# A change to a kernel

A Trainium2 kernel in raw Bass. Each change is traced through the code before it is run; then its result is given, and at the end why.

## The inputs

From the reference program:

~~~python
kernel_name = 'mk_decoder_preln_d4_seqx_r8_79ee2e'
~~~

The reference program's inputs, by name, type and shape:

~~~text
x: float32 [16, 128, 256]
ctx_1024: float32 [16, 128, 128]
fside_BxSx2_0: float32 [16, 128, 2]
mask_BxS2_bf1: bool [16, 128]
L0_attn_q_w: float32 [256, 256]
L0_attn_q_b: float32 [256]
L0_attn_k_w: float32 [256, 256]
L0_attn_k_b: float32 [256]
L0_attn_v_w: float32 [256, 256]
L0_attn_v_b: float32 [256]
L0_attn_o_w: float32 [256, 256]
L0_attn_o_b: float32 [256]
L0_xattn_Wq: float32 [256, 256]
L0_xattn_Wkv: float32 [128, 512]
L0_xattn_Wout: float32 [256, 256]
L0_xattn_bout: float32 [256]
L0_ffn_lut: float32 [16]
L0_ffn_gate_idx: int32 [688, 256]
L0_ffn_up_idx: int32 [688, 256]
L0_ffn_down_idx: int32 [256, 688]
L1_attn_Wq: float32 [256, 256]
L1_attn_bq: float32 [256]
L1_attn_Wk: float32 [256, 64]
L1_attn_bk: float32 [64]
L1_attn_Wv: float32 [256, 64]
L1_attn_bv: float32 [64]
L1_attn_Wo: float32 [64, 256]
L1_attn_bo: float32 [256]
L1_xattn_Wq: float32 [256, 2048]
L1_xattn_Wk: float32 [128, 1024]
L1_xattn_Wv: float32 [128, 1024]
L1_xattn_Wo: float32 [2048, 256]
L1_ffn_router_w: float32 [32, 256]
L1_ffn_e_bias: float32 [32]
L1_ffn_W_gate: float32 [32, 256, 128]
L1_ffn_W_up: float32 [32, 256, 128]
L1_ffn_W_down: float32 [32, 128, 256]
L1_ffn_shared_gate: float32 [256, 256]
L1_ffn_shared_up: float32 [256, 256]
L1_ffn_shared_down: float32 [256, 256]
L2_attn_Wq: float32 [256, 256]
L2_attn_bq: float32 [256]
L2_attn_Wk: float32 [64, 256]
L2_attn_bk: float32 [64]
L2_attn_Wv: float32 [64, 256]
L2_attn_bv: float32 [64]
L2_attn_Wo: float32 [256, 256]
L2_attn_bo: float32 [256]
L2_attn_q_gain: float32 [16]
L2_xattn_Wq: float32 [256, 256]
L2_xattn_bq: float32 [256]
L2_xattn_Wk: float32 [128, 256]
L2_xattn_bk: float32 [256]
L2_xattn_Wv: float32 [128, 256]
L2_xattn_bv: float32 [256]
L2_xattn_Wkv_dca: float32 [128, 512]
L2_xattn_bkv_dca: float32 [512]
L2_xattn_qn_w: float32 [16]
L2_xattn_qn_b: float32 [16]
L2_xattn_kn_w: float32 [16]
L2_xattn_kn_b: float32 [16]
L2_xattn_kn_dca_w: float32 [16]
L2_xattn_kn_dca_b: float32 [16]
L2_xattn_Wo: float32 [256, 256]
L2_xattn_bo: float32 [256]
L2_ffn_w_router: float32 [256, 8]
L2_ffn_w1: float32 [8, 256, 176]
L2_ffn_w2: float32 [8, 176, 256]
L2_ffn_w3: float32 [8, 256, 176]
L2_ffn_ws1: float32 [256, 352]
L2_ffn_ws2: float32 [352, 256]
L2_ffn_ws3: float32 [256, 352]
L3_attn_w_qkv: float32 [6144, 256]
L3_attn_w_out: float32 [256, 2048]
L3_xattn_Wq: float32 [256, 2048]
L3_xattn_Wk: float32 [128, 2048]
L3_xattn_Wv: float32 [128, 2048]
L3_xattn_Wo: float32 [2048, 256]
L3_xattn_gq: float32 [128]
L3_xattn_gk: float32 [128]
L3_ffn_router_weight: float32 [16, 256]
L3_ffn_e_bias: float32 [16]
L3_ffn_w_up: float32 [16, 256, 128]
L3_ffn_w_down: float32 [16, 128, 256]
L3_ffn_shared_up: float32 [256, 512]
L3_ffn_shared_down: float32 [512, 256]
~~~

## The kernel

This version passes the check below. Parts that the changes do not touch are left out, as marked.

~~~python
from contextlib import ExitStack
import numpy as np
import concourse.bass as bass
from concourse import mybir
ALU = mybir.AluOpType
ACT = mybir.ActivationFunctionType
AX = mybir.AxisListType
F32 = mybir.dt.float32
BF16 = mybir.dt.bfloat16
F16 = mybir.dt.float16
I32 = mybir.dt.int32
P = 128
NB = 16
D = 256
# ... lines 15 to 22 left out
W_SCALE = 256.0
# ... lines 24 to 38 left out
    def sb(self, name, shape, dtype=F32):
        return self.stack.enter_context(self.nc.sbuf_tensor(f"{self.name}_{name}", shape, dtype))
# ... lines 41 to 50 left out
class Core:
    def __init__(self, nc, ctx, consts):
        self.nc = nc
        sb = lambda n, s, d=F32: ctx.enter_context(nc.sbuf_tensor(n, s, d))
# ... lines 55 to 63 left out
        self.bank = [ctx.enter_context(nc.psum_tensor(f"bank{i}", [P, 512], F32)) for i in range(8)]
# ... lines 65 to 79 left out
class SplitWeights:
# ... lines 81 to 97 left out
    def split(self, pool, k):
# ... lines 99 to 161 left out
def ffn_layer(nc, core, name, w_in, w_down, width, act, router=None, per=1, split_ahead=()):
# ... lines 163 to 167 left out
    with Layer(nc, name) as L:
        sb, sem = L.sb, L.sem
# ... lines 170 to 209 left out
        with nc.Block() as block:
# ... lines 211 to 309 left out
            def _(pool):
# ... lines 311 to 315 left out
                def split(n, i, u):
# ... lines 317 to 454 left out
            r["bias"] = L.sb("bias", [P, experts])
# ... lines 456 to 556 left out
def placed_experts_layer(nc, core, name, w_in, w_down, placed, experts, capacity, tables):
    G = 4
    K_UP, K_DOWN = 1, 2
    with Layer(nc, name) as L:
        sb, sem = L.sb, L.sem
# ... lines 562 to 576 left out
        back = sb("back", [capacity, G, NB * P], F16)
# ... lines 578 to 600 left out
        with nc.Block() as block:
# ... lines 602 to 620 left out
            def _(pe):
# ... lines 622 to 669 left out
                def slot(e, j, i):
                    if returns(e, j):
                        give_back(e)
                    new, mid, end = (item(e, k) for k in (0, K_UP, K_DOWN))
# ... lines 674 to 683 left out
            def _(dve):
# ... lines 685 to 721 left out
                def slot(e, j, i):
                    new, mid, end = (item(e, k) for k in (-1, K_UP, K_DOWN))
# ... lines 724 to 733 left out
            def _(act):
# ... lines 735 to 753 left out
                def slot(e, j, i):
# ... lines 755 to 759 left out
                    new, mid, end = (item(e, k) for k in (0, K_UP, K_DOWN))
# ... lines 761 to 782 left out
class Norm:
# ... lines 784 to 815 left out
    def normalise(self, dve, b):
        dve.wait_ge(self.rstd_ready, b + 1)
        dve.wait_ge(self.turned, nth(b - 1))
        self.nc.vector.tensor_scalar(self.xn[:, :], pick(self.core.x[:, :, :], b), self.mv[0][:, 0:1],
                                     self.rstd[:, 0:1], ALU.subtract, ALU.mult).then_inc(self.xn_ready, 1)
# ... lines 821 to 827 left out
    def keep(self, act, b, u, users):
# ... lines 829 to 831 left out
        if self.halves:
# ... lines 833 to 837 left out
            self.nc.scalar.copy(self.xnT[u][0][:, :, :], self.whole[:, :, :]).then_inc(self.hi_kept, 1)
# ... lines 839 to 841 left out
    def second_half(self, pool, b, u):
        pool.wait_ge(self.hi_kept, b + 1)
        self.nc.gpsimd.tensor_tensor(self.xnT[u][1][:, :, :], self.whole[:, :, :], self.xnT[u][0][:, :, :],
                                     ALU.subtract).then_inc(self.split, 1)
def wide_attention_layer(nc, core, name, weights, kv_heads, prep, scale, ctxT=None,
                         tables=None, mask=None):
    HC = 4
    NC = 4
    KC = kv_heads // NC
    K_PROJ, K_S, K_E, K_P, K_O = NC, NC + 1, NC + 2, NC + 3, NC + 4
    wq, wk, wv, wo = weights
    with Layer(nc, name) as L:
        sb, sem = L.sb, L.sem
        b_q, b_k, b_v, b_s, b_p, b_o, b_y, b_t = core.bank
# ... lines 856 to 887 left out
        (q_made, k_made, v_made, q_parts, k_parts, sq_ready, ss_ready, rr_ready, q_ready, k_ready, q_turned, turned,
         qT_kept, kT_kept, v_kept, s_made, d_ready, e_ready, sum_ready, p_ready, p_turned, pT_kept,
         o_made, oT_kept, y_made, y_added) = (sem(n) for n in (
# ... lines 891 to 895 left out
        with nc.Block() as block:
# ... lines 897 to 919 left out
            def _(pe):
# ... lines 921 to 932 left out
                def project_out(it):
                    b, u, c, f = it
                    pe.wait_ge(oT_kept, nth(f))
# ... lines 936 to 944 left out
                def turn_q(it, after_norm):
                    b, u, c, f = it
                    pe.wait_ge(q_ready, f + 1)
                    pe.wait_ge(kT_kept, nth(f - 1))
                    if after_norm is not None:
                        pe.wait_ge(norm.kept, nth(after_norm))
                    for j in range(HC):
                        last = nc.tensor.transpose(b_t[:, P * j:P * j + P], q_tok[:, P * j:P * j + P],
                                                   core.ident[:, :])
                    last.then_inc(q_turned, 1)
                def turn_k(it):
                    b, u, c, f = it
                    pe.wait_ge(k_ready, f + 1)
                    pe.wait_ge(qT_kept, nth(f))
                    for j in range(HC):
                        last = nc.tensor.transpose(b_t[:, P * j:P * j + P], k_tok[:, P * j:P * j + P],
                                                   core.ident[:, :])
                    last.then_inc(turned, 1)
                def heads_out(it):
                    b, u, c, f = it
                    pe.wait_ge(pT_kept, nth(f))
                    pe.wait_ge(v_kept, nth(f))
                    pe.wait_ge(oT_kept, nth(f - 1))
                    for j in range(HC):
                        at = P * (j * KC // HC)
                        last = nc.tensor.matmul(b_o[:, P * j:P * j + P], v[c][:, at:at + P],
                                                pT[:, P * j:P * j + P], start=True, stop=True)
                    last.then_inc(o_made, 1)
# ... lines 973 to 988 left out
                def project_q(it):
                    b, u, c, f = it
                    if c == 0:
                        pe.wait_ge(norm.split, b + 1)
# ... lines 993 to 1036 left out
                def project_v(it):
                    b, u, c, f = it
                    w = KC * P
                    pe.wait_ge(v_kept, nth(f - 1))
# ... lines 1041 to 1070 left out
            def _(dve):
# ... lines 1072 to 1085 left out
                def residual(it):
                    b, u, c, f = it
                    dve.wait_ge(y_made, b + 1)
                    xb = pick(core.x[:, :, :], b).rearrange("p a d -> p (a d)")
                    nc.vector.scalar_tensor_tensor(xb, b_y[:, 0:D], 1.0 / W_SCALE, xb, ALU.mult, ALU.add
                                                   ).then_inc(y_added, 1)
                def keep_o(it):
                    b, u, c, f = it
                    dve.wait_ge(o_hi, f + 1)
                    nc.vector.tensor_tensor(oT[c % 2][1][:, :], b_o[:, :], oT[c % 2][0][:, :], ALU.subtract
                                            ).then_inc(oT_kept, 1)
# ... lines 1097 to 1139 left out
                def slot(b, u, c):
                    proj, sc, ex, pr, ou = (behind(b, u, c, k, NC) for k in (K_PROJ, K_S, K_E, K_P, K_O))
                    ln = behind(b, u, c, 0, NC)
# ... lines 1143 to 1170 left out
            def _(act):
# ... lines 1172 to 1175 left out
                def keep_probs(it):
# ... lines 1177 to 1179 left out
                    nc.scalar.copy(pT[:, :], b_p[:, :]).then_inc(pT_kept, 1)
                def keep_o(it):
                    b, u, c, f = it
                    act.wait_ge(o_made, nth(f))
                    nc.scalar.copy(oT[c % 2][0][:, :], b_o[:, :]).then_inc(o_hi, 1)
                def keep_q(it, made, value):
# ... lines 1186 to 1192 left out
                    else:
                        nc.scalar.copy(qT[c % 2][:, :], bank[:, :]).then_inc(qT_kept, 1)
                def keep_k(it, made):
# ... lines 1196 to 1199 left out
                    nc.scalar.copy(kT[c % 2][:, :], bank[:, 0:KC * P]).then_inc(kT_kept, 1)
                def keep_v(it):
# ... lines 1202 to 1204 left out
                    if mask is not None:
                        if c == 0:
                            act.wait_ge(mask_set, b + 1)
                        nc.scalar.activation(v[c][:, :], b_v[:, 0:KC * P], ACT.Copy,
                                             scale=mcol_b[u][:, 0:1]).then_inc(v_kept, 1)
                    else:
                        nc.scalar.activation(v[c][:, :], b_v[:, 0:KC * P], ACT.Copy, scale=1.0 / W_SCALE
                                             ).then_inc(v_kept, 1)
                def exponentials(it):
                    b, u, c, f = it
                    act.wait_ge(d_ready, nth(f))
                    act.wait_ge(p_turned, nth(f - 2))
                    nc.scalar.activation(prob[c % 2][:, :], dif[c % 2][:, :], ACT.Exp, scale=scale
                                         ).then_inc(e_ready, 1)
# ... lines 1219 to 1226 left out
                def slot(b, u, c):
# ... lines 1228 to 1243 left out
                    if c == 2 and behind(b, u, c, 0, NC):
                        norm.keep(act, b, u, ((v_made, nth(NC * (b - 2) + NC - 1)),)
                                  if not (isinstance(b, int) and b < 2) else ())
                        if ctxT is not None:
                            act.wait_ge(ctx_in[u], 16 * (b // 2 + 1))
                            nc.scalar.copy(cT16[u][0][:, :], cT[u][:, :]).then_inc(ctx_hi, 1)
# ... lines 1250 to 1292 left out
def after(eng, sem, n):
    if n > 0:
        eng.wait_ge(sem, n)
SHIFT = 64.0
def small_attention_layer(nc, core, name, weights, loaded, kind, scale, tables, ctxT=None):
    HD = {"axial": 8}.get(kind, 16)
    H = {"axial": 32, "summed": 4}.get(kind, 16)
    SLOT = 4 * HD if kind == "axial" else 64
    R = 1 if kind == "summed" else 2
    NT = 4 * R
    UB = H // NT
# ... lines 1304 to 1306 left out
    split = kind == "split"
# ... lines 1308 to 1314 left out
    F = H * HD
# ... lines 1316 to 1318 left out
    rounds = R if split else 1
    GB = R * NB
    head = lambda g, u, j: 4 * (UB * (g % R) + u) + j
# ... lines 1322 to 1329 stand in the diff
    value_of = lambda s: batch_at(s + LEAD - 1)
    rotate_of = lambda s: batch_at(s + 4)
    key_of = lambda s: batch_at(s + 3)
# ... lines 1333 to 1341 stand in the diff
        taken = []
# ... lines 1343 to 1351 left out
        b_q = b_a if ctxT is not None else b_kv
# ... lines 1353 to 1379 left out
        consts = {n: sb(f"t_{n}", shape, dt) for n, (shape, dt, _) in tables.items()}
# ... lines 1381 to 1386 left out
        if kind == "axial":
            rots = [sb(f"rot{i}", [P, D]) for i in range(2)]
            sin_t, cos_t, turns = (sb(n, [P, NB, HD]) for n in ("sin_t", "cos_t", "turns"))
            whole, angles_ready = sb("whole", [P, NB, HD], I32), sem("angles_ready")
# ... lines 1391 to 1402 stand in the diff
        if split:
# ... lines 1404 to 1406 left out
        (var_ready, rstd_ready, xn_ready, xn16_ready, xn_turned, xnT_kept, biased) = (sem(n) for n in (
            "var_ready", "rstd_ready", "xn_ready", "xn16_ready", "xn_turned", "xnT_kept", "biased"))
        (q_made, kv_made, q_read, k_read, v_kept, ss_ready, rr_ready, q_ready, k_ready, zq_ready, zk_ready) = (
            sem(n) for n in ("q_made", "kv_made", "q_read", "k_read", "v_kept", "ss_ready", "rr_ready",
# ... lines 1411 to 1414 left out
        (o_made, o_read, o_ready, o16_ready, o_turned, oT_kept, y_made, y_added) = (sem(n) for n in (
# ... lines 1416 to 1419 left out
        with nc.Block() as block:
            @block.sync
            def _(sp):
# ... lines 1423 to 1428 left out
                if ctxT is not None:
                    sp.dma_start(cT[:, :, :], ctxT.rearrange("b p t -> p b t")).then_inc(c_in, 16)
# ... lines 1431 to 1440 left out
            def _(pe):
                def turn_norm(b):
# ... lines 1443 to 1454 left out
                def project(b):
                    if b == 0:
                        pe.wait_ge(w_ready, 1)
# ... lines 1458 to 1465 stand in the diff
                                                    start=(n + k == 0), stop=(n == 2 and k == KD - 1))
                    last.then_inc(q_made, 1)
# ... lines 1468 to 1474 stand in the diff
                                                    start=(n + k == 0), stop=(n == 2 and k == parts - 1))
                    last.then_inc(kv_made, 1)
                def turn_k(b):
                    pe.wait_ge(zk_ready, b + 1)
                    after(pe, qT_kept, b if R == 2 else b - 1)
                    after(pe, q2_kept, min(R * b - 2, GB))
                    if kind == "axial":
                        after(pe, q2_also, min(R * b - 2, GB))
                    z = zk[b % NZ][:, :, :].rearrange("p (t a) w -> p t (a w)", t=NTK)
                    for t in range(NTK):
                        last = nc.tensor.transpose(turned16[0:TW, P * t:P * t + P], z[:, t, :], core.ident16[:, :])
                    last.then_inc(k_turned, 1)
                def turn_q(b):
                    pe.wait_ge(zq_ready, b + 1)
                    pe.wait_ge(kT_kept, min(b + (1 if R == 2 else 2), NB))
                    after(pe, q2_kept, min(R * b - 1, GB))
                    if kind == "axial":
                        after(pe, q2_also, min(R * b - 1, GB))
                    z = zq[b % NZ][:, :, :].rearrange("p (t a) w -> p t (a w)", t=NT)
                    for t in range(NT):
                        last = nc.tensor.transpose(turned16[0:TW, P * t:P * t + P], z[:, t, :], core.ident16[:, :])
                    last.then_inc(q_turned, 1)
# ... lines 1497 to 1520 left out
                def turn_again(g):
# ... lines 1522 to 1532 left out
                def scores_by_key(g, u):
# ... lines 1534 to 1559 left out
                def heads_out(g, u):
                    f, b = UB * g + u, g // R
                    if u == 0:
                        if g % R == 0:
                            pe.wait_ge(v_kept, b + 1)
# ... lines 1565 to 1569 left out
                    for j in range(4):
                        h = head(g, u, j)
                        at = W * (h % (H // rounds))
                        hv = W * (h // 4 if kind == "grouped" else h)
                        last = nc.tensor.matmul(b_o[:, at:at + P], pT[f % 3][:, j, :], v_all[b % NV][:, hv:hv + P],
                                                start=True, stop=True)
                    last.then_inc(o_made, 1)
# ... lines 1577 to 1585 stand in the diff
                            last = nc.tensor.transpose(a16[0:FW, at:at + P], o16[:, i, FW * k:FW * k + FW],
                                                       core.ident16[:, :])
# ... lines 1588 to 1595 stand in the diff
                                                    start=(n + k == 0), stop=(n == 2 and k == NF - 1))
                    last.then_inc(y_made, 1)
                pe.wait_ge(tables_ready, 1)
# ... lines 1599 to 1632 stand in the diff
                    nc.vector.memset(t, 0.0)
                dve.drain().then_inc(cleared, 1)
                dve.wait_ge(tables_in, 16 * sum(len(t[2]) for t in tables.values()))
                if causal:
                    nc.vector.tensor_copy(ident_b[:, :], core.ident[:, :])
                    for to, n in ((mask_b, "causal"), (maskT_b, "causalT")):
                        nc.vector.tensor_copy(to[:, :, :], consts[n][:, :].unsqueeze(1).to_broadcast([P, 4, P]))
# ... lines 1640 to 1697 left out
                def normalise(b):
                    dve.wait_ge(rstd_ready, b + 1)
                    after(dve, xn16_ready, b)
                    nc.vector.tensor_scalar(xn[:, :], core.x[:, b, :], mv[:, 0:1], rstd[:, 0:1],
                                            ALU.subtract, ALU.mult).then_inc(xn_ready, 1)
                def lower_norm(b):
                    dve.wait_ge(xn_hi, b + 1)
                    nc.vector.tensor_tensor(xn16[b % 2][:, 1, :], xn[:, :], xn16[b % 2][:, 0, :], ALU.subtract
                                            ).then_inc(xn16_ready, 1)
                def axial(b, second):
# ... lines 1708 to 1713 left out
                    x = src.rearrange("p (h d) -> p h d", h=H)
                    r = rots[second][:, :].rearrange("p (h d) -> p h d", h=H)
                    nc.vector.tensor_tensor(tok[:, :, :], x, cs, ALU.mult)
                    for i in range(2):
                        sn = sin_t[:, b:b + 1, i::2].to_broadcast([P, H, HD // 2])
                        last = nc.vector.tensor_tensor(r[:, :, i::2], x[:, :, 1 - i::2], sn, ALU.mult)
# ... lines 1720 to 1736 stand in the diff
                    sn = consts["sin"][:, :].unsqueeze(1).to_broadcast([P, 8, 8])
                    turns_ = [rot[:, 64 * i:64 * i + 64].rearrange("p (h d) -> p h d", h=8) for i in range(4)]
# ... lines 1739 to 1745 left out
                    for i, (tok, ready) in enumerate(((q_tok[b % 2], q_ready), (k_tok[b % 2], k_ready))):
                        s = slice(4 * i, 4 * i + 4)
# ... lines 1748 to 1763 stand in the diff
                    nc.vector.tensor_reduce(ss[:, :], r, AX.X, ALU.add)
# ... lines 1765 to 1767 left out
                    nc.vector.tensor_tensor(a, x, consts["cos"][:, :].unsqueeze(1).to_broadcast([P, 20, HD]), ALU.mult)
# ... lines 1769 to 1775 left out
                def grouped_norm(b, a):
# ... lines 1777 to 1783 left out
                                            ).then_inc(q_ready, 1)
# ... lines 1785 to 1795 stand in the diff
                                                   ALU.mult, ALU.add).then_inc(q_read, 1)
                    dve.wait_ge(kv_made, b + 1)
                    kv = b_kv[:, :].rearrange("p (h a d) -> p h a d", h=H, a=2)
                    bias = consts["bias"][:, D:].rearrange("p (h a d) -> p h a d", h=H, a=2)
                    nc.vector.scalar_tensor_tensor(x[:, H:, :], kv[:, :, 0, :], 1.0 / W_SCALE, bias[:, :, 0, :],
                                                   ALU.mult, ALU.add)
                    after(dve, v_kept, b)
# ... lines 1803 to 1808 stand in the diff
                    dve.drain()
# ... lines 1810 to 1813 left out
                    wb = consts["affine_w"][:, :].rearrange("p (a d) -> p a d", a=2).unsqueeze(2).to_broadcast(
# ... lines 1815 to 1827 left out
                prepare = {"axial": axial, "summed": summed, "grouped": grouped, "split": layered}[kind]
# ... lines 1829 to 1863 left out
                def residual(b):
                    dve.wait_ge(y_made, b + 1)
                    dve.wait_ge(biased, b + 1)
                    nc.vector.scalar_tensor_tensor(core.x[:, b, :], b_a[:, 0:D], 1.0 / W_SCALE, core.x[:, b, :],
                                                   ALU.mult, ALU.add).then_inc(y_added, 1)
                def keep_also(g):
# ... lines 1870 to 1874 left out
                                                     turned16[rows, 0:4 * P].rearrange("p (j q) -> p j q", j=4))
# ... lines 1876 to 1909 stand in the diff
                    act.wait_ge(angles_ready, 2)
# ... lines 1911 to 1913 left out
                for key, w in wide_w.items():
                    nc.scalar.activation(w16[key][0][0:w.shape[0]], w, ACT.Copy, scale=W_SCALE).then_inc(w_hi, 1)
                def keep_norm(b):
                    act.wait_ge(xn_turned, b + 1)
                    after(act, q_made, b)
                    nc.scalar.copy(xnT16[:, :, :, :].rearrange("p i k t -> p (i k t)"), a16[:, 0:2 * D]
                                   ).then_inc(xnT_kept, 1)
                def keep_qT(b):
                    act.wait_ge(q_turned, b + 1)
                    after(act, s_made, UB * R * (b - 1))
                    nc.scalar.copy(qT[b % 2][0:TW, :, :].rearrange("p n t -> p (n t)"), turned16[0:TW, 0:P * NT]
                                   ).then_inc(qT_kept, 1)
                def keep_kT(b):
                    act.wait_ge(k_turned, b + 1)
                    after(act, st_made, UB * R * (b - NK + 1))
                    if kind != "summed" and b >= 2:
                        act.wait_ge(k_spread[b % 2], 16 * UB * (b // 2))
                    nc.scalar.copy(kT[b % NK][0:TW, :, :].rearrange("p n t -> p (n t)"), turned16[0:TW, 0:P * NTK]
                                   ).then_inc(kT_kept, 1)
# ... lines 1933 to 1944 left out
                def exponentials(g, u):
                    f = UB * g + u
                    act.wait_ge(st_made, f + 1)
                    after(act, o_made, f - 2)
                    nc.scalar.activation(pT[f % 3][:, :, :].rearrange("p h k -> p (h k)"), b_st[f % 2][:, :], ACT.Exp,
                                         scale=scale).then_inc(e_ready, 1)
                def keep_values(b):
                    after(act, o_made, UB * R * (b - NV + 1))
                    if kind == "axial":
                        act.wait_ge(k_read, b + 1)
                        nc.scalar.activation(v[b % NV][:, :, 0:HD], b_kv[:, D:2 * D].rearrange("p (h d) -> p h d", h=H),
# ... lines 1956 to 1962 stand in the diff
                        src = v_raw[:, :].rearrange("p (h d) -> p h d", h=H)
                        for a in range(parts):
                            at = (HD + 1) * a
                            last = nc.scalar.activation(v[b % NV][:, :, at:at + HD], src, ACT.Copy,
                                                        scale=consts["part"][:, a:a + 1])
                        last.then_inc(v_kept, 1)
                def keep_oT(b):
                    act.wait_ge(o_turned, b + 1)
                    after(act, y_made, b)
                    nc.scalar.copy(oT16[0:FW, :, :, :].rearrange("p i k t -> p (i k t)"), a16[0:FW, 0:2 * NF * P]
                                   ).then_inc(oT_kept, 1)
                def upper_norm(b):
                    act.wait_ge(xn_ready, b + 1)
                    after(act, xn_turned, b - 1)
                    nc.scalar.copy(xn16[b % 2][:, 0, :], xn[:, :]).then_inc(xn_hi, 1)
                def upper_q(b):
                    act.wait_ge(q_ready, b + 1)
                    after(act, q2_turned, R * (b - NZ + 1))
                    twice = zq[b % NZ][:, :, 0:4 * HD].rearrange("p h (a d) -> p h a d", d=HD)[:, :, 0:3:2, :]
                    nc.scalar.copy(twice, q_tok[b % 2][:, :, :].unsqueeze(2).to_broadcast([P, H, 2, HD])
                                   ).then_inc(q_hi, 1)
                def upper_k(b):
                    act.wait_ge(k_ready, b + 1)
                    after(act, k_turned, b - NZ + 1)
                    z, src = zk[b % NZ], k_tok[b % 2]
                    nc.scalar.copy(z[:, :, 0:2 * HD].rearrange("p h (a d) -> p h a d", d=HD),
                                   src[:, :, :].unsqueeze(2).to_broadcast([P, HK, 2, HD])).then_inc(k_hi, 1)
                def upper_out(b):
                    act.wait_ge(o_ready, b + 1)
                    after(act, o_turned, b)
                    nc.scalar.copy(o16[:, 0, :], o_tok[:, :, :].rearrange("p h d -> p (h d)")).then_inc(o_hi, 1)
# ... lines 1994 to 2024 stand in the diff
            def _(pool):
                for u in range(NZ):
                    nc.gpsimd.memset(zq[u][:, :, :], 0.0)
                    nc.gpsimd.memset(zk[u][:, :, :], 0.0)
                for u in range(NV):
# ... lines 2030 to 2056 left out
                def split_ctx(b):
# ... lines 2058 to 2068 left out
                def head_rsqrt(b):
                    pool.wait_ge(ss_ready, b + 1)
                    nc.gpsimd.tensor_tensor(rr[:, :], ss[:, :], core.minus_half[:, 0:n_rr], ALU.pow
                                            ).then_inc(rr_ready, 1)
# ... lines 2073 to 2084 left out
                    nc.gpsimd.tensor_tensor(o16[:, 1, :], o_tok[:, :, :].rearrange("p h d -> p (h d)"), o16[:, 0, :],
                                            ALU.subtract).then_inc(o16_ready, 1)
# ... lines 2087 to 2108 stand in the diff
        self.nc, self.cols = nc, indices.shape[1] // NB
# ... lines 2110 to 2144 left out
def linear_attention_layer(nc, core, name, weights, loaded, tables, look_up):
    H, HD, EPS = 16, 16, 1e-6
# ... lines 2147 to 2149 left out
    K_PROJ, K_KV, K_OUT, K_Y = 1, 2, 3, 4
    peeled = 3
    with Layer(nc, name) as L:
        sb, sem = L.sb, L.sem
# ... lines 2154 to 2156 left out
        raw, low, e = sb("raw", [P, 512]), sb("low", [P, 512]), sb("e", [P, 512])
# ... lines 2158 to 2162 left out
        consts = {n: sb(f"t_{n}", [P, w]) for n, (w, _) in tables.items()}
        tables_in, tables_done = sem("tables_in"), sem("tables_done")
        (qkv_made, low_ready, e_ready, feat_ready, turned, qT_kept, kv_made, kv_kept, o_made, o_kept,
         o_turned, oT_kept, y_made, y_kept) = (sem(n) for n in (
             "qkv_made", "low_ready", "e_ready", "feat_ready", "turned", "qT_kept", "kv_made", "kv_kept",
             "o_made", "o_kept", "o_turned", "oT_kept", "y_made", "y_kept"))
        with nc.Block() as block:
            @block.sync
            def _(sp):
                for n, (_, src) in tables.items():
                    sp.dma_start(consts[n][:, :], src).then_inc(tables_in, 16)
# ... lines 2174 to 2176 left out
            def _(pe):
# ... lines 2178 to 2181 left out
                def project(b, u):
                    pe.wait_ge(norm.kept, nth(b))
                    pe.wait_ge(feat_ready, nth(b - 1))
                    for bank, w, n in ((b_qk, wqk, 512), (b_v, wv, D)):
                        for k in range(KD):
                            last = nc.tensor.matmul(bank[:, 0:n], norm.xnT[u][:, k, :], w[:, k, :],
                                                    start=(k == 0), stop=(k == KD - 1))
                    last.then_inc(qkv_made, 1)
# ... lines 2190 to 2209 left out
                def turn_out(b, u):
                    pe.wait_ge(o_kept, nth(b))
                    pe.wait_ge(oT_kept, nth(b - 1))
                    for k in range(KD):
                        last = nc.tensor.transpose(b_ot[:, P * k:P * k + P], o_tok[:, P * k:P * k + P], core.ident[:, :])
                    last.then_inc(o_turned, 1)
                def project_out(b, u):
                    pe.wait_ge(oT_kept, nth(b))
                    pe.wait_ge(y_kept, nth(b - 1))
                    for k in range(KD):
                        last = nc.tensor.matmul(b_y[:, 0:D], oT[:, k, :], wo[:, k, :],
                                                start=(k == 0), stop=(k == KD - 1))
                    last.then_inc(y_made, 1)
                def slot(b, u, c):
                    pj, kvs, out, fin = (behind(b, u, c, k, 1) for k in (K_PROJ, K_KV, K_OUT, K_Y))
# ... lines 2225 to 2238 left out
            def _(dve):
# ... lines 2240 to 2244 left out
                def features(b, u, new):
# ... lines 2246 to 2248 left out
                    nc.vector.tensor_scalar(low[:, :], raw[:, :], 0.0, None, ALU.min).then_inc(low_ready, 1)
# ... lines 2250 to 2277 left out
                def residual(b, u):
                    dve.drain()
                    dve.wait_ge(y_made, nth(b))
                    xb = pick(core.x[:, :, :], b).rearrange("p a d -> p (a d)")
                    nc.vector.tensor_tensor(yb[:, :], b_y[:, 0:D], consts["out_bias"][:, :], ALU.add
                                            ).then_inc(y_kept, 1)
                    dve.drain()
                    nc.vector.tensor_tensor(xb, xb, yb[:, :], ALU.add)
                def slot(b, u, c):
                    pj, kvs, out, fin = (behind(b, u, c, k, 1) for k in (K_PROJ, K_KV, K_OUT, K_Y))
                    new = behind(b, u, c, 0, 1)
# ... lines 2289 to 2308 left out
            def _(act):
# ... lines 2310 to 2312 left out
                def slot(b, u, c):
                    pj, kvs, out, fin = (behind(b, u, c, k, 1) for k in (K_PROJ, K_KV, K_OUT, K_Y))
                    if fin:
                        act.wait_ge(o_turned, nth(fin[0]))
                        held(act, y_made, nth(fin[0] - 1))
                        nc.scalar.copy(oT[:, :, :].rearrange("p k t -> p (k t)"), b_ot[:, 0:D]).then_inc(oT_kept, 1)
# ... lines 2319 to 2325 left out
                    if pj:
                        act.wait_ge(low_ready, nth(pj[0]))
                        act.wait_ge(feat_ready, nth(pj[0] - 1))
# ... lines 2329 to 2431 left out
def program(nc, a, out, layers):
    with ExitStack() as ctx:
# ... lines 2434 to 2483 left out
        get = lambda n: ahead.get(n, ())
# ... lines 2485 to 2531 left out
~~~

## The check

Each version is built for the chip and then run in the instruction-level simulator with its race detector on. The run must end, and the outputs must be finite and agree with the reference within bounds. A version can fail by a data race, a semaphore race, a deadlock, NaN or inf, wrong values, a read of memory that it has not written, or a refusal by the build. The simulator fills memory that was never written with NaN and refuses most reads of bytes that still belong to an earlier tile.

## Change 1, to the kernel above

~~~diff
--- before.py
+++ after.py
@@ -1322,8 +1322,8 @@
     def batch_at(step):
         b, rest = divmod(step, R)
         return b if rest == 0 and 0 <= b < NB else None
-    LEAD = 6 if kind in ("grouped", "split") else 4
-    STEPS = range(-LEAD - 2, GB + 4)
+    LEAD = {"axial": 4, "summed": 5}.get(kind, 6)
+    STEPS = range(-LEAD - 2, GB + R + 3)
     weigh_of = lambda s: batch_at(s + LEAD + 2)
     norm_of = lambda s: batch_at(s + LEAD + 1)
     project_of = lambda s: batch_at(s + LEAD)
@@ -1333,9 +1333,11 @@
     split_of = lambda s: batch_at(s + 2)
     turn_of = lambda s: batch_at(s + 1)
     close_of = lambda s: batch_at(s - R - 1)
-    finish_of = lambda s: batch_at(s - R - 2)
-    NZ, NK, NV = (2, 2, LEAD // 2 + 1) if R == 2 else (3, 3, 5)
-    AHEAD = (LEAD + R + 2) // R
+    finish_of = lambda s: batch_at(s - 2 * R - 1)
+    add_of = lambda s: batch_at(s - 2 * R - 2)
+    NZ, NK, NV = (2, 3, LEAD // 2 + 1) if R == 2 else (3, 3, 5)
+    AHEAD = (LEAD + 2 * R + 1) // R
+    LATE = 0 if kind == "axial" else 1
     block_of = lambda s: s if 0 <= s < GB else None
     with Layer(nc, name) as L:
         sb, sem = L.sb, L.sem
@@ -1391,12 +1393,13 @@
         q_tok = [sb(f"q_tok{u}", [P, H, HD]) for u in range(2)]
         k_tok = [sb(f"k_tok{u}", [P, HK, HD]) for u in range(2)]
         if kind == "summed":
-            rot, raw, pair = sb("rot", [P, D]), sb("raw", [P, 384]), sb("pair", [P, 2, 4, 16])
+            rot, pair = sb("rot", [P, D]), sb("pair", [P, 2, 4, 16])
         if kind == "grouped":
-            rot, raw, turnd = sb("rot", [P, 320]), sb("raw", [P, 384]), sb("turnd", [P, 320])
+            rot, turnd = sb("rot", [P, 320]), sb("turnd", [P, 320])
         if split:
             rot, v_raw = sb("rot", [P, 512]), sb("v_raw", [P, D])
-            raws = [sb(f"raw{u}", [P, 512]) for u in range(2)]
+        if kind != "axial":
+            raws = [sb(f"raw{u}", [P, 512 if split else 384]) for u in range(2)]
         if kind in ("grouped", "split"):
             n_rr = 20 if kind == "grouped" else 32
             ss, rr = sb("ss", [P, n_rr]), sb("rr", [P, n_rr])
@@ -1458,8 +1461,6 @@
                     pe.wait_ge(xnT_kept, b + 1)
                     if ctxT is None:
                         after(pe, q_read, b)
-                    else:
-                        after(pe, oT_kept, b - AHEAD + 1)
                     for n, (i, j) in enumerate(HALVES):
                         for k in range(KD):
                             last = nc.tensor.matmul(b_q[:, 0:QW], xnT16[:, i, k, :], w16["q"][j][:, k, :],
@@ -1468,7 +1469,8 @@
                 def project_ctx(b):
                     pe.wait_ge(c_split, b + 1)
                     after(pe, k_read, b)
-                    after(pe, v_kept, b)
+                    if kind == "axial":
+                        after(pe, v_kept, b)
                     for n, (i, j) in enumerate(HALVES):
                         for k in range(parts):
                             last = nc.tensor.matmul(b_kv[:, :], c16[b % 2][:, k, i, :], w16["kv"][j][:, k, :],
@@ -1577,9 +1579,7 @@
                 def turn_out(b):
                     pe.wait_ge(o16_ready, b + 1)
                     after(pe, y_added, b)
-                    pe.wait_ge(xnT_kept, min(b + AHEAD + 1, NB))
-                    if ctxT is not None and b + AHEAD >= NB:
-                        pe.wait_ge(q_read, NB)
+                    pe.wait_ge(q_read if ctxT is not None else xnT_kept, min(b + AHEAD + 1, NB))
                     for i in range(2):
                         for k in range(NF):
                             at = P * (NF * i + k)
@@ -1588,8 +1588,6 @@
                     last.then_inc(o_turned, 1)
                 def project_out(b):
                     pe.wait_ge(oT_kept, b + 1)
-                    if ctxT is not None:
-                        pe.wait_ge(q_read, min(b + AHEAD + 1, NB))
                     for n, (i, j) in enumerate(HALVES):
                         for k in range(NF):
                             last = nc.tensor.matmul(b_a[:, 0:D], oT16[0:FW, i, k, :], w16["o"][j][0:FW, k, :],
@@ -1599,34 +1597,35 @@
                 for s in STEPS:
                     new, back = block_of(s), block_of(s - 1)
                     pj, kt, tn, fin = project_of(s), split_of(s), turn_of(s), finish_of(s)
-                    if new is not None:
-                        for u in range(min(2, UB)):
+                    for u in range(min(2, UB)):
+                        if new is not None:
                             scores(new, u)
+                    for u in range(min(2, UB)):
+                        if back is not None:
+                            scores_by_key(back, u)
+                    if kt is not None:
+                        turn_k(kt)
+                    if tn is not None:
+                        turn_q(tn)
                     if pj is not None:
-                        turn_norm(pj)
                         if ctxT is not None:
                             project_ctx(pj)
-                    if back is not None:
-                        scores_by_key(back, 0)
-                    if fin is not None:
-                        turn_out(fin)
+                        turn_norm(pj)
                     for u in range(UB):
-                        if back is not None and u + 1 < UB:
-                            scores_by_key(back, u + 1)
-                        if pj is not None and u == 0:
-                            project(pj)
-                        if kt is not None and u == UB // 4:
-                            turn_k(kt)
-                        if tn is not None and u == UB // 4:
-                            turn_q(tn)
+                        if fin is not None and u == UB // 2:
+                            turn_out(fin)
+                        if back is not None:
+                            heads_out(back, u)
                         if new is not None and u + 2 < UB:
                             scores(new, u + 2)
-                        if fin is not None and u == UB - 1:
-                            project_out(fin)
-                        if new is not None and u == UB - 1:
-                            turn_again(new)
-                        if back is not None:
-                            heads_out(back, u)
+                        if back is not None and u + 2 < UB:
+                            scores_by_key(back, u + 2)
+                    if new is not None:
+                        turn_again(new)
+                    if pj is not None:
+                        project(pj)
+                    if fin is not None:
+                        project_out(fin)
             @block.vector
             def _(dve):
                 for t in diagonal + (q2X if spread else []):
@@ -1720,17 +1719,18 @@
                     last.then_inc(read, 1)
                     dve.drain()
                     nc.vector.tensor_tensor(tok[:, :, :], tok[:, :, :], r, ALU.add).then_inc(ready, 1)
-                def summed(b, second):
-                    if second:
-                        return
+                def summed(b, stage):
+                    if stage == 1:
+                        return summed_turned(b)
                     dve.wait_ge(q_made, b + 1)
-                    after(dve, v_kept, b)
-                    nc.vector.scalar_tensor_tensor(raw[:, :], b_q[:, 0:384], 1.0 / W_SCALE, consts["bias"][:, :],
+                    after(dve, v_kept, b - 1)
+                    nc.vector.scalar_tensor_tensor(raws[b % 2][:, :], b_q[:, 0:384], 1.0 / W_SCALE, consts["bias"][:, :],
                                                    ALU.mult, ALU.add).then_inc(q_read, 1)
-                    dve.drain()
-                    nc.vector.tensor_reduce(pair[:, 0, :, :], raw[:, 0:D].rearrange("p (h g d) -> p h d g", h=4, g=4),
+                def summed_turned(b):
+                    dve.drain()
+                    nc.vector.tensor_reduce(pair[:, 0, :, :], raws[b % 2][:, 0:D].rearrange("p (h g d) -> p h d g", h=4, g=4),
                                             AX.X, ALU.add)
-                    nc.vector.tensor_copy(pair[:, 1, :, :], raw[:, D:D + 64].rearrange("p (h d) -> p h d", h=4))
+                    nc.vector.tensor_copy(pair[:, 1, :, :], raws[b % 2][:, D:D + 64].rearrange("p (h d) -> p h d", h=4))
                     dve.drain()
                     x = pair[:, :, :, :].rearrange("p a h d -> p (a h) d")
                     cs = consts["cos"][:, :].unsqueeze(1).to_broadcast([P, 8, 8])
@@ -1748,16 +1748,19 @@
                         nc.vector.tensor_tensor(tok[:, :, 0:8], turns_[0][:, s, :], turns_[1][:, s, :], ALU.subtract)
                         nc.vector.tensor_tensor(tok[:, :, 8:16], turns_[2][:, s, :], turns_[3][:, s, :], ALU.add)
                         dve.drain().then_inc(ready, 1)
-                def grouped(b, second):
+                def grouped(b, stage):
                     a = turnd[:, :].rearrange("p (h d) -> p h d", h=20)
-                    if second:
+                    if stage == 1:
+                        return grouped_squares(b, a)
+                    if stage == 2:
                         return grouped_norm(b, a)
                     dve.wait_ge(q_made, b + 1)
-                    after(dve, v_kept, b)
-                    nc.vector.scalar_tensor_tensor(raw[:, :], b_q[:, 0:384], 1.0 / W_SCALE, consts["bias"][:, :],
+                    after(dve, v_kept, b - 1)
+                    nc.vector.scalar_tensor_tensor(raws[b % 2][:, :], b_q[:, 0:384], 1.0 / W_SCALE, consts["bias"][:, :],
                                                    ALU.mult, ALU.add).then_inc(q_read, 1)
-                    dve.drain()
-                    x = raw[:, 0:320].rearrange("p (h d) -> p h d", h=20)
+                def grouped_squares(b, a):
+                    dve.drain()
+                    x = raws[b % 2][:, 0:320].rearrange("p (h d) -> p h d", h=20)
                     r = rot[:, :].rearrange("p (h d) -> p h d", h=20)
                     nc.vector.tensor_tensor(r, x, x, ALU.mult)
                     dve.drain()
@@ -1785,11 +1788,13 @@
                     nc.vector.tensor_tensor(k_tok[b % 2][:, :, :], a[:, 16:20, :],
                                             ss[:, 16:20].unsqueeze(2).to_broadcast([P, 4, HD]), ALU.mult
                                             ).then_inc(k_ready, 1)
-                def layered(b, second):
+                def layered(b, stage):
                     n = 2 * H
                     x = raws[b % 2][:, :].rearrange("p (h d) -> p h d", h=n)
                     four = lambda t: t.rearrange("p (a h d) -> p a h d", a=2, h=H)
-                    if second:
+                    if stage == 1:
+                        return layered_squares(b, x, four)
+                    if stage == 2:
                         return layered_norm(b, x, four)
                     dve.wait_ge(q_made, b + 1)
                     nc.vector.scalar_tensor_tensor(raws[b % 2][:, 0:D], b_q[:, 0:D], 1.0 / W_SCALE, consts["bias"][:, 0:D],
@@ -1803,6 +1808,8 @@
                     nc.vector.scalar_tensor_tensor(v_raw[:, :].rearrange("p (h d) -> p h d", h=H), kv[:, :, 1, :],
                                                    1.0 / W_SCALE, bias[:, :, 1, :], ALU.mult, ALU.add
                                                    ).then_inc(k_read, 1)
+                def layered_squares(b, x, four):
+                    n = 2 * H
                     dve.drain()
                     r = rot[:, :].rearrange("p (h d) -> p h d", h=n)
                     nc.vector.tensor_tensor(r, x, x, ALU.mult)
@@ -1876,34 +1883,35 @@
                     last.then_inc(q2_also, 1)
                 for s in STEPS:
                     new, done = block_of(s), block_of(s - 2)
-                    wg, ln, pj, rt, fin = weigh_of(s), norm_of(s), project_of(s), rotate_of(s), finish_of(s - 1)
+                    wg, ln, pj, vl, rt, ad = (weigh_of(s), norm_of(s), project_of(s), value_of(s), rotate_of(s),
+                                              add_of(s))
+                    if ad is not None:
+                        residual(ad)
                     if done is not None and (rounds > 1 or done % R == R - 1):
                         keep_out(done)
-                    if fin is not None:
-                        residual(fin)
                     if ln is not None and R == 1:
                         normalise(ln)
                     for u in range(UB):
                         if new is not None:
                             find_max(new, u)
-                        if ln is not None and R == 2 and u == 0:
+                        if pj is not None and u == 0:
+                            lower_norm(pj)
+                        if vl is not None and u == 0:
+                            prepare(vl, 0)
+                        if ln is not None and R == 2 and u == UB - 1:
                             normalise(ln)
                         if wg is not None and u == 0:
                             moments(wg)
-                        if pj is not None and kind == "axial" and u == 2:
-                            prepare(pj, False)
+                        if vl is not None and kind == "axial" and u == 2:
+                            prepare(vl, 1)
                     if new is not None:
                         keep_max(new)
-                    if ln is not None:
-                        lower_norm(ln)
-                    if pj is not None and kind == "axial":
-                        prepare(pj, True)
                     if new is not None and kind == "axial":
                         keep_also(new)
+                    if vl is not None and kind != "axial":
+                        prepare(vl, 1)
                     if rt is not None and kind in ("grouped", "split"):
-                        prepare(rt, True)
-                    if pj is not None and kind != "axial":
-                        prepare(pj, False)
+                        prepare(rt, 2)
             @block.scalar
             def _(act):
                 if kind == "axial":
@@ -1956,7 +1964,7 @@
                                              ACT.Copy, scale=1.0 / W_SCALE).then_inc(v_kept, 1)
                     elif causal:
                         act.wait_ge(q_read, b + 1)
-                        nc.scalar.copy(v[b % NV][:, :, 0:HD], raw[:, D + 64:D + 128].rearrange("p (h d) -> p h d", h=4)
+                        nc.scalar.copy(v[b % NV][:, :, 0:HD], raws[b % 2][:, D + 64:D + 128].rearrange("p (h d) -> p h d", h=4)
                                        ).then_inc(v_kept, 1)
                     else:
                         act.wait_ge(k_read, b + 1)
@@ -1994,31 +2002,33 @@
                 act.wait_ge(zeroed, 1)
                 for s in STEPS:
                     new, back = block_of(s), block_of(s - 1)
-                    ln, pj, vl, ky, sp_, tn, cl, fin = (norm_of(s), project_of(s), value_of(s), key_of(s), split_of(s),
+                    ln, pj, vl, ky, sp_, tn, cl, fin = (norm_of(s), project_of(s), value_of(s - LATE), key_of(s), split_of(s),
                                                         turn_of(s), close_of(s), finish_of(s))
+                    if back is not None:
+                        exponentials(back, 0)
+                    if back is not None and UB > 1:
+                        exponentials(back, 1)
+                    if sp_ is not None:
+                        keep_kT(sp_)
+                    if tn is not None:
+                        keep_qT(tn)
                     if pj is not None:
                         keep_norm(pj)
-                    if back is not None:
-                        exponentials(back, 0)
+                    for u in range(2, UB):
+                        if back is not None:
+                            exponentials(back, u)
+                    if sp_ is not None:
+                        upper_q(sp_)
+                    if cl is not None:
+                        upper_out(cl)
+                    if fin is not None:
+                        keep_oT(fin)
+                    if ln is not None:
+                        upper_norm(ln)
                     if vl is not None:
                         keep_values(vl)
-                    if fin is not None:
-                        keep_oT(fin)
-                    if cl is not None:
-                        upper_out(cl)
-                    for u in range(UB):
-                        if back is not None and u + 1 < UB:
-                            exponentials(back, u + 1)
-                        if sp_ is not None and u == UB // 4:
-                            keep_kT(sp_)
-                        if tn is not None and u == UB // 4:
-                            keep_qT(tn)
-                        if sp_ is not None and u == 0:
-                            upper_q(sp_)
-                        if ln is not None and u == UB // 2:
-                            upper_norm(ln)
-                        if ky is not None and u == UB - 1:
-                            upper_k(ky)
+                    if ky is not None:
+                        upper_k(ky)
                     if new is not None:
                         keep_q2T(new)
             @block.gpsimd
@@ -2087,22 +2097,22 @@
                 if not split:
                     pool.wait_ge(tables_in, 16 * sum(len(t[2]) for t in tables.values()))
                 for s in STEPS:
-                    wg, ln, pj, ky, sp_, cl = (weigh_of(s), norm_of(s), project_of(s), key_of(s), split_of(s),
+                    wg, ln, vl, ky, sp_, cl = (weigh_of(s), norm_of(s), value_of(s), key_of(s), split_of(s),
                                                close_of(s))
                     if wg is not None:
                         rsqrt(wg)
                     if cl is not None:
                         lower_out(cl)
                     if ln is not None:
-                        if ctxT is not None:
-                            split_ctx(ln)
                         add_bias(ln)
+                    if wg is not None and ctxT is not None:
+                        split_ctx(wg)
                     if sp_ is not None:
                         lower_q(sp_)
                     if ky is not None:
                         lower_k(ky)
-                    if pj is not None and kind in ("grouped", "split"):
-                        head_rsqrt(pj)
+                    if vl is not None and kind in ("grouped", "split"):
+                        head_rsqrt(vl)
 class LookUp:
     ENTRIES = 16
     def __init__(self, nc, core, L, indices, table, out):
~~~

### Trace

1. The hunks in order.
 - Schedule constants: LEAD becomes 4 (axial), 5 (summed), 6 (others). STEPS ends at GB+R+3. finish_of moves to s-2R-1 and add_of is new at s-2R-2. NK goes from 2 to 3 for R==2, AHEAD changes, LATE is new.
 - Buffers: `raw` becomes `raws[0..1]` for summed and grouped.
 - PE `project`: the ctx wait on oT_kept goes. `project_ctx`: the v_kept wait stays only for axial.
 - `turn_out` waits on q_read (ctx) or xnT_kept. `project_out` loses its q_read wait. The PE slot order is rewritten.
 - DVE: stages 0, 1, 2 and a new loop order. `keep_values` reads raws. ACT and Pool orders are rewritten, with split_ctx moved to wg and head_rsqrt to vl.

2. Step arithmetic. batch_at(step) gives b when step = R·b. With R=2, LEAD=6: weigh at s=2b-8, norm 2b-7, project 2b-6, value 2b-5, rotate 2b-4, key 2b-3, split 2b-2, turn 2b-1, scores at 2b and 2b+1, close 2b+3, finish 2b+5, add 2b+6. For b=15 add is at 36, and STEPS ends at GB+R+3=37 exclusive, so 36 is included. For R=1 (summed): add at b+4=19, end 16+4=20, included. The first weigh is at -LEAD-2, the first step. Covered.

3. AHEAD and bank b_a. `turn_out(b)` writes a16, read by keep_oT, and project_out(b) writes b_a. turn_norm also uses a16 (keep_norm reads a16[:,0:2*D]). For ctx, b_q is b_a, so q products live there too.
 - R=2, LEAD=6: finish at 2b+5; AHEAD=(6+5)//2=5. Project of batch p at 2p-6; at s=2b+5 (odd) there is no project. The latest before is 2p-6≤2b+4, p=b+5. `min(b+6,NB)` counts batches 0..b+5. Matches.
 - Axial: LEAD=4 and, if R=2, AHEAD=9//2=4. Project at 2p-4≤2b+4 gives p=b+4, count b+5. Matches.
 - R=1, LEAD=5: AHEAD=(5+3)//1=8. finish at b+3, project at p-5: p=b+8 in the same step. turn_norm(pj) comes before turn_out(fin) on PE, count b+9. project(pj) follows turn_out, and precedes project_out(fin).

4. Summed, R=1: does project(pj) collide with turn_out's data? Summed is causal without ctx in its dve code (b_q read with 0:384, raws). With ctxT None, b_q=b_kv, so project writes b_kv, not b_a. turn_out waits xnT_kept b+9, which keep_norm posts earlier in the ACT step. ACT's keep_norm precedes keep_oT, and turn_norm precedes turn_out. That wait resolves.

5. turn_norm against the previous finisher. Does turn_norm(p) overwrite a16 while keep_oT of an earlier batch reads it? Its lines (1443 on) are left out; the waits inside are unseen, possibly on oT_kept with AHEAD. An expression `after(pe, oT_kept, b - AHEAD)`: for R=2, project p at 2p-6 must follow finish of f with 2f+5<2p-6, f≤p-6, count p-5 = p-AHEAD. For R=1, f+3<p-5, f≤p-9, count p-8 = p-AHEAD. The removed line in project used b-AHEAD+1. In the old order turn_out came between turn_norm and project, so the same convention held: count with the same-step finisher included only when R=1. Here project in ctx needs R=2, so finisher oT_kept p-AHEAD is required and turn_norm's waiting would cover it, being earlier on PE.

6. b_a with ctx: project(p) writes b_a at 2p-6; residual(f) reads b_a for y. Finish f at 2f+5, residual at 2f+6. project(f+6) runs in step 2f+6 on PE. Does it wait on y_added f+1? project waits: xnT_kept, and the removed `oT_kept` line only. Whether turn_norm waits y_added is not printed. turn_norm writes a16, and if a16 aliases b_a's bank, turn_norm must already wait for y_added, since its transposes would overwrite y. The names `b_a` and `a16[:, 0:2 * D]` share the suffix; turn_out's `after(pe, y_added, b)` before writing a16 shows the alias. In the old order, PE ran project_out(fin) and then in the next step turn_norm, so a y_added wait there is the natural form; the lines are left out.

7. turn_out under q_read, for ctx. At s=2b+5 with b_a holding q of batch b+5 (project at 2b+4), turn_out needs q_read ≥ b+6 (split). DVE posts it in prepare(vl,0) at value step 2(b+5)-5=2b+5, after find_max(new,0). Is there a cycle? PE in step 2b+5: scores, scores_by_key, turns, then heads_out(back,0..) then turn_out at u=UB//2. DVE in step 2b+5: residual (none, odd), keep_out(done), find_max(new,0), lower_norm (none), prepare. keep_out(done=2b+3) needs o_made for step-(2b+4) heads, already issued. find_max(new,0) needs scores(new,0), issued first. k_made by project_ctx(b+5) in step 2b+4. No cycle.

8. lower_norm(pj) at u==0 in DVE, step 2p-6, needs xn_hi from upper_norm at ACT step 2p-7. turn_norm(pj) on PE in step 2p-6 waits xn16_ready and precedes heads_out. Before it PE has issued scores 0,1, so find_max(new,0) can go. For axial, prepare(vl,0) follows at step of value. But value_of=s+LEAD-1, so project at s and value at s+1. normalise at u==UB-1 in step 2p-7; upper_norm comes late in ACT at the same step, after exponentials(back,·). Those need st_made of back, issued by PE without dependence on normalise. Closes.
 For R=1: normalise(ln) precedes find_max, lower_norm(pj=ln-1). `normalise(b)` does after(xn16_ready, b), meaning lower_norm(b-1) must have executed. At R=1 the step has ln = b and pj = b-1. normalise(ln) comes BEFORE the find_max loop and lower_norm(pj=b-1) comes after, in the same step on the same DVE queue. norm_of(s)=s+LEAD+1, project_of(s)=s+LEAD, so ln=pj+1 at R=1. With ln=1: wait xn16_ready ≥ 1, posted only by lower_norm(0), which is queued later on the same engine.

9. Is the loop really so for R=1? `if ln is not None and R == 1: normalise(ln)` is a context line placed before `for u in range(UB)`. The old code had lower_norm(ln) at the end of the same step, so lower_norm(0) ran in step s0 and normalise(1) in s0+1. Now in step s0+1=-LEAD=-5 (summed): ln=1, pj=0. `dve.wait_ge(rstd_ready, 2)`, then `after(dve, xn16_ready, 1)` with n=1>0 so it waits. lower_norm(0) stands after it. xn16_ready increments are printed only in lower_norm, `.then_inc(xn16_ready, 1)`. DVE would stop there for good.

10. Does any other engine post xn16_ready? Pool lines 2030–2084 are partly left out: rsqrt, add_bias, split_ctx, lower_q, lower_k, lower_out. The name xn16_ready is the DVE subtraction's signal; a second poster would break the counts b and b+1. Does R=1 occur? `R = 1 if kind == "summed" else 2`, and summed is a real kind with H=4, used by the causal branch. Whether program calls it lies in left-out lines; the kernel carries `{"axial": 8}` beside summed code edited by this very diff, and the hunk sets LEAD for "summed", so a call is likely.

11. For R=2 the same wait is harmless: normalise(b) at 2b-7 and lower_norm(b-1) at 2(b-1)-6=2b-8, one step earlier. Only the summed kind meets the cycle.

12. Remaining places. raws[b%2]: stage 0 of batch b waits v_kept b-1, so keep_values(b-2) is done; stage 1 reads on DVE behind its opening `dve.drain()`. NK=3 with `k_spread[b % 2]` counted 16·UB·(b//2): for b=2 it waits for the spread of batch 0 on k_spread[0], stricter than needed. Space grows by one 1536-byte raws buffer and a kT, modest.

13. Weighing: the DVE self-wait at summed batch 1 is certain on every schedule once that layer is run: normalise(1) waits for an increment from lower_norm(0) behind it on an in-order queue. PE then waits for xn and every engine stops. The forecast is a hang; the doubt left is whether the summed layer is called and the unseen waits in turn_norm.

Verdict before the run: it deadlocks (chance of passing: 10 in 100).

### Result

The version deadlocked.

~~~text
DeadlockException: Deadlock detected!
simulate(): machine quiescent with 30 timeline(s) still parked — deadlock:
  core 0 I-7513: parked on SemWait { wait: SyncWait { sync_type: semaphore, id: 117, ant_name: Some("l1a_xn16_ready"), wait_mode: sem_ge_imm, wait_value: Some(1), wait_reg: None }, receive_overhead_ns: 29 }
  core 0 I-8620: parked on SemWait { wait: SyncWait { sync_type: semaphore, id: 117, ant_name: Some("l1a_xn16_ready"), wait_mode: sem_ge_imm, wait_value: Some(1), wait_reg: None }, receive_overhead_ns: 7 }
  core 0 I-9295: parked on SemWait { wait: SyncWait { sync_type: semaphore, id: 118, ant_name: Some("l1a_xn_turned"), wait_mode: sem_ge_imm, wait_value: Some(1), wait_reg: None }, receive_overhead_ns: 8 }
[cut]
~~~

## Trying a fix

Step 9 found it: "l1a_xn16_ready" at value 1 fits `normalise(1)` and, likely, PE's `turn_norm(0)`; "l1a_xn_turned" at 1 fits ACT's `keep_norm(0)`. For R == 1, `lower_norm(pj)` has to precede `normalise(ln)`; R == 2 has them in different steps.

~~~diff
--- before.py
+++ after.py
@@ -1890,4 +1890,6 @@
                     if done is not None and (rounds > 1 or done % R == R - 1):
                         keep_out(done)
+                    if pj is not None and R == 1:
+                        lower_norm(pj)
                     if ln is not None and R == 1:
                         normalise(ln)
@@ -1895,5 +1897,5 @@
                         if new is not None:
                             find_max(new, u)
-                        if pj is not None and u == 0:
+                        if pj is not None and R == 2 and u == 0:
                             lower_norm(pj)
                         if vl is not None and u == 0:
~~~

With R == 1, `lower_norm(b - 1)` now posts the count before `normalise(b)` waits for it. Its own wait, `xn_hi`, is met by `upper_norm` in the previous ACT step, which needs nothing from this DVE step. No count or buffer changes, and R == 2 keeps its order. The remaining risk is a second fault in later batches or layers, above all in the left-out waits of `turn_norm` and `keep_out`. Chance of passing: 80 in 100.

The patched version passed the check.

The run confirms the order at R == 1: the patch cures the fault, and the wait still guards `xn`. Stage positions at R == 2 stay as changed. For "summed", `find_max(new, 0)` now stands behind `lower_norm` too, so that part of the new order is given up. Since UB is 1 there, calling `normalise(ln)` in the loop after `lower_norm(pj)` is another place, untested. The `turn_norm` reading guessed at left-out lines; the patched version was not run on a chip.

## Why change 1 failed

The deciding rule is the code's order on one engine: a wait may not stand ahead of an instruction on the same queue whose increment it needs. The Trainium skill's PSUM page calls VectorE's queue strict FIFO. The earlier kernel called `lower_norm(ln)` late in the same step, so each batch was posted one step before the next `normalise` at R=1. A chip would hang too (not run).

The trace in hindsight. Steps 8 and 9 decided it, and the patched version's pass bears them out.

Step 5 is false: "count with the same-step finisher included only when R=1". In the old order, with R=2 and LEAD=6, finish ran at 2f+4 and project at 2p-6. Both fall in one step for f=p-5, giving the count p-4, which is `b - AHEAD + 1` with AHEAD 5. Step 7 is false in "k_made by project_ctx(b+5)": that function posts `kv_made`. Step 6 is false in "in the next step turn_norm" for the ctx kinds it treats: with R=2 the old finish ran at 2f+4, an even step, and `turn_norm` runs only in even steps, so the next one came two steps later.

Steps 5 and 6 rested on the left-out body of `turn_norm`, and step 10 guessed that the summed layer is called. The deadlock supports that call; the patched version leaves the waits of `turn_norm` unseen, though it passes with them.

To carry over. When a change to a software-pipelined loop moves a stage to another step, or to another place in its step, recheck for each rate (here R=1 and R=2) that a wait which needs an increment from its own in-order engine still stands behind the instruction that posts it.
